# A change to a kernel

A Trainium2 kernel in Tile for eight cores. Each change is traced through the code before it is run; then its result is given, and at the end why.

## The inputs

From the reference program:

~~~python
kernel_name = 'mk_conv_seq_d1_conv_nhwc192_7ff0d2'
~~~

The reference program's inputs, by name, type and shape, before any split over the cores:

~~~text
x: bfloat16 [16, 64, 64, 192]
L0_conv_g1: bfloat16 [192]
L0_conv_b1: bfloat16 [192]
L0_conv_w_qkv: bfloat16 [192, 576]
L0_conv_b_qkv: bfloat16 [576]
L0_conv_rel_pos: bfloat16 [6, 15, 15]
L0_conv_w_proj: bfloat16 [192, 192]
L0_conv_b_proj: bfloat16 [192]
L0_conv_g2: bfloat16 [192]
L0_conv_b2: bfloat16 [192]
L0_conv_w_mlp1: bfloat16 [192, 768]
L0_conv_b_mlp1: bfloat16 [768]
L0_conv_w_mlp2: bfloat16 [768, 192]
L0_conv_b_mlp2: bfloat16 [192]
~~~

## The kernel

This version passes the check below. Lines that stand in the diff are not repeated here, as marked.

~~~python
# ... lines 1 to 3 stand in the diff
import concourse.tile as tile
BF = mybir.dt.bfloat16
F32 = mybir.dt.float32
ACTF = mybir.ActivationFunctionType
ALU = mybir.AluOpType
AX = mybir.AxisListType
ENG = mybir.EngineType
NST = 16
def input_shard_spec():
    return {"x": (("core_a", "core_b", "hbm"), None, None, None)}
def host_tables():
    ident = np.eye(128, dtype=np.float32)
    permf = np.zeros((128, 128), np.float32)
    for c in range(8):
        for gg in range(2):
            for pr in range(8):
                permf[pr * 16 + (2 * c + gg + 1) % 16, c * 16 + gg * 8 + pr] = 1
    permb = np.zeros((128, 128), np.float32)
    for w in range(2):
        for s in range(4):
            for gg in range(2):
                for pr in range(8):
                    permb[w * 64 + s * 16 + gg * 8 + pr, s * 32 + pr * 4 + 2 * w + gg] = 1
    p = np.arange(128)
    lo_r = ((p & 7) < 4).astype(np.float32)
    lo_c = (((p >> 3) & 1) == 0).astype(np.float32)
    w1 = (p >= 64)
    msk = np.stack([lo_r, 1 - lo_r, np.where(w1, lo_c, 1), np.where(w1, 1 - lo_c, 1)], 1).astype(np.float32)
    permr = np.zeros((128, 128), np.float32)
    for w in range(2):
        for s in range(4):
# ... lines 35 to 41 stand in the diff
    out = outs[0][:, :, :, :]
    g1, b1 = ins["L0_conv_g1"], ins["L0_conv_b1"]
    w_qkv, b_qkv = ins["L0_conv_w_qkv"], ins["L0_conv_b_qkv"]
    rel_pos = ins["L0_conv_rel_pos"]
    w_proj, b_proj = ins["L0_conv_w_proj"], ins["L0_conv_b_proj"]
# ... lines 47 to 343 stand in the diff
~~~

## The check

Each version is built for the chip and then run in the instruction-level simulator with its race detector on. The run must end, and the outputs must be finite and agree with the reference within bounds. A version can fail by a data race, a semaphore race, a deadlock, NaN or inf, wrong values, a read of memory that it has not written, or a refusal by the build. The simulator fills memory that was never written with NaN and refuses most reads of bytes that still belong to an earlier tile. Tile gives a tile its slot at its first write; tiles of one tag take their slots in the order in which the code first writes them, while other ready work may be reordered; a deadlock over slots is found when the kernel is built.

## Change 1, to the kernel above

~~~diff
--- before.py
+++ after.py
@@ -1,3 +1,5 @@
+from contextlib import ExitStack
+import ml_dtypes
 import numpy as np
 from concourse import mybir, bass
 from concourse.libnrt import PhysicalAddress, get_dma_mask_from_physical, logical_to_physical_core_id
@@ -35,7 +37,7 @@
             for gg in range(2):
                 for pr in range(8):
                     permr[(7 - 4 * gg - s) * 8 + 7 - pr, w * 64 + s * 16 + gg * 8 + pr] = 1
-    return np.concatenate([ident, permf, permb, permr, msk], 1)
+    return np.concatenate([ident, permf, permb, permr], 1).astype(ml_dtypes.bfloat16), msk
 def kernel(tc, ins, outs):
     nc = tc.nc
     x = ins["x"][:, :, :, :]
@@ -47,297 +49,352 @@
     g2, b2 = ins["L0_conv_g2"], ins["L0_conv_b2"]
     w_m1, b_m1 = ins["L0_conv_w_mlp1"], ins["L0_conv_b_mlp1"]
     w_m2, b_m2 = ins["L0_conv_w_mlp2"], ins["L0_conv_b_mlp2"]
-    from contextlib import ExitStack
     with ExitStack() as es:
         es.enter_context(nc.allow_non_contiguous_dma(reason="small parameter vectors"))
         es.enter_context(nc.allow_low_precision("bf16 activations"))
+        es.enter_context(tc.manual_schedule())
         pers = es.enter_context(tc.tile_pool(name="pers", bufs=1))
         dpool = es.enter_context(tc.tile_pool(name="dram", bufs=1, space=bass.MemoryType.DRAM))
+        wk = es.enter_context(tc.tile_pool(name="wk", bufs=2))
         land = [dpool.tile([7, 128, 768], BF, name=f"land{i}") for i in range(NST)]
-        xt = []
+        xt = [pers.tile([128, 768], BF, name=f"x{i}") for i in range(NST)]
         def rows(i):
             b, r = divmod(i, 8)
             if r < 7:
                 return [(0, 128, b, 8 * r + 4, 8)]
             return [(0, 64, b, 60, 4), (64, 64, b, 0, 4)]
         def load(i):
-            t = pers.tile([128, 768], BF, name=f"x{i}")
             for p0, n, b, r0, nr in rows(i):
-                nc.sync.dma_start(out=t[p0:p0 + n, :], in_=x[b, r0:r0 + nr, :, :].rearrange("r (g s) c -> (r g) (s c)", s=4))
-            xt.append(t)
+                nc.sync.dma_start(out=xt[i][p0:p0 + n, :], in_=x[b, r0:r0 + nr, :, :].rearrange("r (g s) c -> (r g) (s c)", s=4))
+        perm_h, msk_h = host_tables()
+        perm_d = nc.inline_tensor(perm_h, name="host_tables_0")
+        msk_d = nc.inline_tensor(msk_h, name="host_tables_1")
+        one_d = nc.inline_tensor(np.ones((1, NST * 1024), ml_dtypes.bfloat16), name="host_tables_2")
+        perms = pers.tile([128, 512], BF, name="perms")
+        wq = pers.tile([96, 2, 576], BF, name="wq")
+        vecs = pers.tile([96, 4, 2], BF, name="vecs")
+        bq = pers.tile([96, 6], BF, name="bq")
+        wp = pers.tile([97, 2, 192], BF, name="wp")
+        bpr = pers.tile([1, 192], BF, name="bpr")
+        msk = pers.tile([128, 4], F32, name="msk")
+        relr = pers.tile([64, 6, 120], BF, name="relr")
+        w1 = pers.tile([96, 2, 768], BF, name="w1")
+        bm1 = pers.tile([128, 6], BF, name="bm1")
+        w2 = pers.tile([128, 6, 192], BF, name="w2")
+        b2bc = pers.tile([128, 192], BF, name="b2bc")
+        aTa = pers.tile([97, NST, 2, 512], BF, name="aTa")
+        aT = [aTa[:, i] for i in range(NST)]
+        def half(v):
+            return v[:].rearrange("(a p) -> p a", p=96)
         load(0)
-        tab_d = nc.inline_tensor(host_tables(), name="host_tables_0")
-        tab = pers.tile([128, 516], F32, name="tab")
-        nc.scalar.dma_start(out=tab[:], in_=tab_d[:, :])
-        wq = pers.tile([96, 2, 576], BF, name="wq")
         nc.scalar.dma_start(out=wq[:], in_=w_qkv[:, :].rearrange("(a p) n -> p a n", p=96))
-        vecs = pers.tile([96, 4, 2], BF, name="vecs")
-        for k, v in enumerate((g1, b1, g2, b2)):
-            nc.scalar.dma_start(out=vecs[:, k, :], in_=v[:].rearrange("(a p) -> p a", p=96))
-        bq = pers.tile([96, 6], BF, name="bq")
-        nc.scalar.dma_start(out=bq[:], in_=b_qkv[:].rearrange("(a p) -> p a", p=96))
-        wp = pers.tile([97, 2, 192], BF, name="wp")
-        nc.scalar.dma_start(out=wp[0:96, :, :], in_=w_proj[:, :].rearrange("(a p) n -> p a n", p=96))
-        bpr = pers.tile([1, 192], BF, name="bpr")
-        nc.scalar.dma_start(out=bpr[:], in_=b_proj[:].unsqueeze(0))
+        nc.scalar.dma_start(out=vecs[:, 0, :], in_=half(g1))
+        nc.scalar.dma_start(out=vecs[:, 1, :], in_=half(b1))
+        nc.scalar.dma_start(out=bq[:], in_=half(b_qkv))
+        nc.sync.dma_start(out=perms[:], in_=perm_d[:, :])
         load(1)
-        relr = pers.tile([64, 6, 120], BF, name="relr")
         rp = rel_pos[:, :, :]
         for cj in range(8):
             src = bass.AP(rp.tensor, rp.offset + cj, [[15, 8], [225, 6], [1, 113]])
-            nc.gpsimd.dma_start(out=relr[8 * cj:8 * cj + 8, :, 0:113], in_=src)
+            nc.sync.dma_start(out=relr[8 * cj:8 * cj + 8, :, 0:113], in_=src)
         load(2)
+        nc.sync.dma_start(out=msk[:], in_=msk_d[:, :])
         load(3)
-        w1 = pers.tile([96, 2, 768], BF, name="w1")
-        nc.sync.dma_start(out=w1[:], in_=w_m1[:, :].rearrange("(a p) n -> p a n", p=96))
-        bm1 = pers.tile([128, 6], BF, name="bm1")
-        nc.sync.dma_start(out=bm1[:], in_=b_m1[:].rearrange("(a p) -> p a", p=128))
-        w2 = pers.tile([128, 6, 192], BF, name="w2")
-        nc.sync.dma_start(out=w2[:], in_=w_m2[:, :].rearrange("(a p) n -> p a n", p=128))
-        b2bc = pers.tile([128, 192], BF, name="b2bc")
-        nc.sync.dma_start(out=b2bc[:], in_=b_m2[:].partition_broadcast(128))
+        nc.sync.dma_start(out=wp[0:96, :, :], in_=w_proj[:, :].rearrange("(a p) n -> p a n", p=96))
+        nc.sync.dma_start(out=bpr[:], in_=b_proj[:].unsqueeze(0))
+        nc.sync.dma_start(out=aTa[96:97, :, :, :], in_=one_d[:, :].rearrange("p (i a n) -> p i a n", i=NST, a=2))
         for i in range(4, NST):
             load(i)
-        perms = pers.tile([128, 512], BF, name="perms")
-        nc.vector.tensor_copy(perms[:], tab[:, 0:512])
+        nc.sync.dma_start(out=vecs[:, 2, :], in_=half(g2))
+        nc.sync.dma_start(out=vecs[:, 3, :], in_=half(b2))
+        nc.sync.dma_start(out=w1[:], in_=w_m1[:, :].rearrange("(a p) n -> p a n", p=96))
+        nc.sync.dma_start(out=bm1[:], in_=b_m1[:].rearrange("(a p) -> p a", p=128))
+        nc.sync.dma_start(out=w2[:], in_=w_m2[:, :].rearrange("(a p) n -> p a n", p=128))
+        nc.sync.dma_start(out=b2bc[:], in_=b_m2[:].partition_broadcast(128))
         ident, permf, permb, permr = (perms[:, 128 * k:128 * k + 128] for k in range(4))
         vecf = pers.tile([96, 4, 2], F32, name="vecf")
-        nc.vector.tensor_copy(vecf[:], vecs[:])
         wqs = pers.tile([96, 2, 576], BF, name="wqs")
         w1s = pers.tile([96, 2, 768], BF, name="w1s")
-        for a in range(2):
-            nc.vector.tensor_scalar(wqs[:, a, :], wq[:, a, :], vecf[:, 0, a:a + 1], None, ALU.mult)
         qkb = pers.tile([96, 6], F32, name="qkb")
         bm1f = pers.tile([128, 6], F32, name="bm1f")
         bvb = pers.tile([96, 2], BF, name="bvb")
-        with tc.tile_pool(name="ps0", bufs=1, space=bass.MemoryType.PSUM) as ps0:
-            pq = ps0.tile([96, 6], F32, name="pq")
+        mhalf = pers.tile([128, 4], F32, name="mhalf")
+        nc.gpsimd.memset(mhalf[:], -0.5)
+        EB = [pers.tile([128, 3, 4, 2, 64], BF, name=f"eb{k}") for k in range(2)]
+        NV = 3
+        V = [pers.tile([128, 4, 6, 33], BF, name=f"v{i}") for i in range(NV)]
+        for v in V:
+            nc.gpsimd.memset(v[:, :, :, 32:33], 1.0)
+        zr = pers.tile([128, NST, 24], F32, name="zr")
+        ot = [pers.tile([128, 768], BF, name=f"o{i}") for i in range(NST)]
+        S = {}
+        def setup_qkv(ps):
+            nc.vector.tensor_copy(vecf[:, 0:2, :], vecs[:, 0:2, :])
+            for a in range(2):
+                nc.vector.tensor_scalar(wqs[:, a, :], wq[:, a, :], vecf[:, 0, a:a + 1], None, ALU.mult)
+            pq = ps.tile([96, 6], F32, name="pq", tag="mm", bufs=3)
             for m in range(6):
                 for a in range(2):
                     nc.tensor.matmul(pq[:, m:m + 1], wq[:, a, 96 * m:96 * m + 96], vecs[:, 1, a:a + 1], start=(a == 0), stop=(a == 1))
             nc.vector.tensor_tensor(qkb[:], pq[:], bq[:], ALU.add)
+        def setup_bias(ps):
+            relj = ps.tile([128, 6, 128], F32, name="relj", tag="sc", bufs=1)
+            for k in range(3):
+                nc.tensor.matmul(relj[:, 2 * k:2 * k + 2, 0:113], permr[0:64, :], relr[:, 2 * k:2 * k + 2, 0:113], start=True, stop=True)
+            e0, e1, f0, f1 = (wk.tile([128, 6, 64], BF, name=f"e{k}", tag=f"e{k}", bufs=1) for k in range(4))
+            for h in range(6):
+                for s in range(4):
+                    nc.scalar.activation(e0[:, h, s * 16:s * 16 + 16].rearrange("p (g r) -> p g r", g=2),
+                                         relj[:, h, 0:120].rearrange("p (r k) -> p r k", k=15)[:, :, s:8:4].rearrange("p r g -> p g r"), ACTF.Exp)
+            cols = "p h (s a r) -> p (h s) a r"
+            rws = "p h (s a r) -> p (h s) a r"
+            for dst, src, r, col in ((e1, e0, 8, 2), (f0, e0, 4, 0), (f1, e1, 4, 0)):
+                d = dst[:].rearrange("p h (q a r) -> p (h q) a r", a=2, r=r)
+                s_ = src[:].rearrange("p h (q a r) -> p (h q) a r", a=2, r=r)
+                for v in range(2):
+                    nc.gpsimd.tensor_scalar(d[:, :, v, :], s_[:, :, v, :], msk[:, col + v:col + v + 1], None, ALU.mult)
+            for k, (lo, hi) in enumerate(((e0, e1), (f0, f1))):
+                for t in range(4):
+                    srcT = hi if t == 3 else lo
+                    nc.gpsimd.tensor_copy(EB[k][:, :, t, :, :], srcT[:].rearrange("p (b a) i -> p a b i", b=2))
+        def setup_proj(ps):
             nc.vector.tensor_copy(bvb[:], qkb[:, 4:6])
-            pb = ps0.tile([1, 192], F32, name="pb")
+            pb = ps.tile([1, 192], F32, name="pb", tag="mm", bufs=3)
             for a in range(2):
                 nc.tensor.matmul(pb[:], bvb[:, a:a + 1], wp[0:96, a, :], start=(a == 0), stop=(a == 1))
-            bo = pers.tile([1, 192], F32, name="bo")
+            bo = wk.tile([1, 192], F32, name="bo", tag="bo", bufs=1)
             nc.vector.tensor_tensor(bo[:], pb[:], bpr[:], ALU.add)
-            boh = pers.tile([1, 2, 192], BF, name="boh")
+            boh = wk.tile([1, 2, 192], BF, name="boh", tag="boh", bufs=1)
             nc.vector.tensor_copy(boh[:, 0, :], bo[:])
             nc.vector.tensor_tensor(boh[:, 1, :], bo[:], boh[:, 0, :], ALU.subtract)
             nc.vector.tensor_copy(wp[96:97, :, :], boh[:])
+        def setup_mlp(ps):
+            nc.vector.tensor_copy(vecf[:, 2:4, :], vecs[:, 2:4, :])
             for a in range(2):
-                nc.vector.tensor_scalar(w1s[:, a, :], w1[:, a, :], vecf[:, 2, a:a + 1], None, ALU.mult)
-            pm = ps0.tile([128, 6], F32, name="pm")
+                nc.gpsimd.tensor_scalar(w1s[:, a, :], w1[:, a, :], vecf[:, 2, a:a + 1], None, ALU.mult)
+            pm = ps.tile([128, 6], F32, name="pm", tag="mm", bufs=3)
             for m in range(6):
                 for a in range(2):
                     nc.tensor.matmul(pm[:, m:m + 1], w1[:, a, 128 * m:128 * m + 128], vecs[:, 3, a:a + 1], start=(a == 0), stop=(a == 1))
             nc.vector.tensor_tensor(bm1f[:], pm[:], bm1[:], ALU.add)
-        EB = [pers.tile([128, 3, 4, 2, 64], BF, name=f"eb{k}") for k in range(2)]
-        e0 = pers.tile([128, 6, 64], BF, name="e0")
-        e1 = pers.tile([128, 6, 64], BF, name="e1")
-        f0 = pers.tile([128, 6, 64], BF, name="f0")
-        f1 = pers.tile([128, 6, 64], BF, name="f1")
-        with tc.tile_pool(name="psr", bufs=1, space=bass.MemoryType.PSUM) as psr:
-            relj = psr.tile([128, 6, 128], F32, name="relj")
-            for k in range(3):
-                nc.tensor.matmul(relj[:, 2 * k:2 * k + 2, 0:113], permr[0:64, :], relr[:, 2 * k:2 * k + 2, 0:113], start=True, stop=True)
-            for h in range(6):
-                for s in range(4):
-                    nc.scalar.activation(e0[:, h, s * 16:s * 16 + 16].rearrange("p (g r) -> p g r", g=2),
-                                         relj[:, h, 0:120].rearrange("p (r k) -> p r k", k=15)[:, :, s:8:4].rearrange("p r g -> p g r"), ACTF.Exp)
-        def mask_cols(dst, src):
-            d = dst[:].rearrange("p h (s a r) -> p (h s) a r", a=2, r=8)
-            s_ = src[:].rearrange("p h (s a r) -> p (h s) a r", a=2, r=8)
-            for v in range(2):
-                nc.vector.tensor_scalar(d[:, :, v, :], s_[:, :, v, :], tab[:, 514 + v:515 + v], None, ALU.mult)
-        def mask_rows(dst, src):
-            d = dst[:].rearrange("p h (q a r) -> p (h q) a r", a=2, r=4)
-            s_ = src[:].rearrange("p h (q a r) -> p (h q) a r", a=2, r=4)
-            for v in range(2):
-                nc.vector.tensor_scalar(d[:, :, v, :], s_[:, :, v, :], tab[:, 512 + v:513 + v], None, ALU.mult)
-        mask_cols(e1, e0)
-        mask_rows(f0, e0)
-        mask_rows(f1, e1)
-        for k, (lo, hi) in enumerate(((e0, e1), (f0, f1))):
-            for t in range(4):
-                srcT = hi if t == 3 else lo
-                nc.vector.tensor_copy(EB[k][:, :, t, :, :], srcT[:].rearrange("p (b a) i -> p a b i", b=2))
-        NV = 3
-        V = [pers.tile([128, 4, 6, 33], BF, name=f"v{i}") for i in range(NV)]
-        for v in V:
-            nc.vector.memset(v[:, :, :, 32:33], 1.0)
-        aT = [pers.tile([97, 2, 512], BF, name=f"at{i}") for i in range(NST)]
-        for a in aT:
-            nc.vector.memset(a[96:97, :, :], 1.0)
-        zr = pers.tile([128, NST, 24], F32, name="zr")
-        ot = [pers.tile([128, 768], BF, name=f"o{i}") for i in range(NST)]
-        wk = es.enter_context(tc.tile_pool(name="wk", bufs=2))
-        ps = es.enter_context(tc.tile_pool(name="ps", bufs=1, space=bass.MemoryType.PSUM))
-        def layernorm(src, name):
-            st = wk.tile([128, 4, 6], F32, name=f"st_{name}", tag="st", bufs=3)
-            mv = wk.tile([128, 4, 2], F32, name=f"mv_{name}", tag="mv", bufs=3)
-            rs = wk.tile([128, 4], F32, name=f"rs_{name}", tag="rs", bufs=3)
-            xn = wk.tile([128, 4, 192], BF, name=f"xn_{name}", tag="xn", bufs=3)
+        def ln_stats(key, src):
+            st = wk.tile([128, 4, 6], F32, name="st", tag="st")
+            mv = wk.tile([128, 4, 2], F32, name="mv", tag="mv")
+            ve = wk.tile([128, 4], F32, name="ve", tag="ve")
+            rs = wk.tile([128, 4], F32, name="rs", tag="rs")
+            nm = wk.tile([128, 4], F32, name="nm", tag="nm")
+            nb = wk.tile([128, 4], F32, name="nb", tag="nb")
             for s in range(4):
                 nc.vector.bn_stats(st[:, s, :], src[:, s, :])
             for s in range(4):
                 nc.vector.bn_aggr(mv[:, s, :], st[:, s, :])
-            ve = wk.tile([128, 4], F32, name=f"ve_{name}", tag="ve", bufs=3)
             nc.gpsimd.tensor_scalar(ve[:], mv[:, :, 1], 1e-5, None, ALU.add)
             nc.gpsimd.tensor_tensor(rs[:], ve[:], mhalf[:], ALU.pow)
+            nc.gpsimd.tensor_scalar(nm[:], mv[:, :, 0], -1.0, None, ALU.mult)
+            nc.gpsimd.tensor_tensor(nb[:], nm[:], rs[:], ALU.mult)
+            S[key] = (src, mv, rs, nb)
+        def ln_apply(key, on_act):
+            src, mv, rs, nb = S.pop(key)
+            xn = wk.tile([128, 4, 192], BF, name="xn", tag="xn")
             for s in range(4):
-                nc.vector.tensor_scalar(xn[:, s, :], src[:, s, :], mv[:, s, 0:1], rs[:, s:s + 1], ALU.subtract, ALU.mult)
-            return xn
-        mhalf = pers.tile([128, 4], F32, name="mhalf")
-        nc.gpsimd.memset(mhalf[:], -0.5)
-        st_ = {}
-        def stage_a(i):
-            xs = xt[i][:].rearrange("p (s c) -> p s c", s=4)
-            xn = layernorm(xs, "a")
-            pt = ps.tile([96, 2, 512], BF, name="pt", tag="pt", bufs=1)
-            for a in range(2):
-                pv = pt[:, a, :].rearrange("p (c s q) -> p c s q", c=8, s=4)
-                for s in range(4):
-                    nc.tensor.transpose(pv[:, :, s, :], xn[:, s, 96 * a:96 * a + 96], permf)
-            hT = wk.tile([96, 2, 512], BF, name="hT", tag="hT")
-            nc.vector.tensor_copy(hT[:], pt[:])
-            qk = wk.tile([96, 4, 512], BF, name="qk", tag="qk")
-            for m in range(4):
-                pm_ = ps.tile([96, 512], F32, name="pqk", tag="mm", bufs=4)
+                if s >= 4 - on_act:
+                    nc.scalar.activation(xn[:, s, :], src[:, s, :], ACTF.Identity, bias=nb[:, s:s + 1], scale=rs[:, s:s + 1])
+                else:
+                    nc.vector.tensor_scalar(xn[:, s, :], src[:, s, :], mv[:, s, 0:1], rs[:, s:s + 1], ALU.subtract, ALU.mult)
+            S[key] = xn
+        def xs_of(i):
+            return xt[i][:].rearrange("p (s c) -> p s c", s=4)
+        with tc.tile_pool(name="psa", bufs=1, space=bass.MemoryType.PSUM) as ps:
+            def a_fwd(i):
+                xn = S.pop(("a", i))
+                pt = ps.tile([96, 2, 512], BF, name="pt", tag="pt", bufs=2)
                 for a in range(2):
-                    nc.tensor.matmul(pm_[:], wqs[:, a, 96 * m:96 * m + 96], hT[:, a, :], start=(a == 0), stop=(a == 1))
-                if m % 2 == 0:
-                    nc.scalar.activation(qk[:, m, :], pm_[:], ACTF.Identity, bias=qkb[:, m:m + 1])
-                else:
-                    nc.vector.tensor_scalar(qk[:, m, :], pm_[:], qkb[:, m:m + 1], None, ALU.add)
-            v = V[i % NV]
-            for th in range(2):
-                pv_ = ps.tile([128, 2, 192], F32, name="pv", tag="mm", bufs=4)
-                for tt in range(2):
-                    t = 2 * th + tt
+                    pv = pt[:, a, :].rearrange("p (c s q) -> p c s q", c=8, s=4)
+                    for s in range(4):
+                        nc.tensor.transpose(pv[:, :, s, :], xn[:, s, 96 * a:96 * a + 96], permf)
+                hT = wk.tile([96, 2, 512], BF, name="hT", tag="hT")
+                nc.vector.tensor_copy(hT[:], pt[:])
+                S["h", i] = hT
+            def a_qkv(i):
+                hT = S.pop(("h", i))
+                qk = wk.tile([96, 4, 512], BF, name="qk", tag="qk")
+                for m in (0, 2, 1, 3):
+                    pm_ = ps.tile([96, 512], F32, name="pqk", tag="mm", bufs=3)
                     for a in range(2):
-                        nc.tensor.matmul(pv_[:, tt, :], hT[:, a, 128 * t:128 * t + 128], wqs[:, a, 384:576], start=(a == 0), stop=(a == 1))
-                dst = v[:, 2 * th:2 * th + 2, :, 0:32]
-                src = pv_[:].rearrange("p t (h d) -> p t h d", h=6)
-                nc.scalar.activation(dst, src, ACTF.Copy)
-            st_[i] = (qk, v)
-        def stage_b(i):
-            qk, v = st_[i]
-            sc = ps.tile([128, 3, 4, 2, 64], F32, name="sc", tag="sc", bufs=1)
-            for t in range(4):
-                for hb in range(2):
-                    for hh in range(3):
-                        for w in range(2):
-                            c0 = (2 * t + w) * 64
-                            nc.tensor.matmul(sc[64 * w:64 * w + 64, hh, t, hb, :],
-                                             qk[32 * hh:32 * hh + 32, 2 + hb, c0:c0 + 64],
-                                             qk[32 * hh:32 * hh + 32, hb, c0:c0 + 64], start=True, stop=True,
-                                             tile_position=(32 * hh, 64 * w))
-            pe = wk.tile([128, 3, 4, 2, 64], BF, name="pe", tag="pe")
-            nc.scalar.activation(pe[:], sc[:], ACTF.Exp, scale=float(32 ** -0.5))
-            pp = wk.tile([128, 3, 4, 2, 64], BF, name="pp", tag="pp")
-            nc.vector.tensor_tensor(pp[:], pe[:], EB[1 if i % 8 == 7 else 0][:], ALU.mult)
-            st_[i] = (v, pp)
-        def stage_c(i):
-            v, pp = st_.pop(i)
-            po = [ps.tile([128, 2, 6, 33], F32, name=f"po{k}", tag="mm", bufs=4) for k in range(2)]
-            for ph in range(2):
-                for tt in range(2):
-                    for h in range(6):
-                        hb, hh = divmod(h, 3)
-                        for w in range(2):
-                            k = w ^ ph
-                            t = 2 * k + tt
-                            nc.tensor.matmul(po[k][64 * w:64 * w + 64, tt, h, :],
-                                             pp[64 * w:64 * w + 64, hh, t, hb, :],
-                                             v[64 * w:64 * w + 64, t, h, :], start=True, stop=True,
-                                             tile_position=(64 * w, 64 * w))
-            at = wk.tile([128, 4, 192], BF, name="atk", tag="atk")
-            for k in range(2):
-                z = zr[:, i, 12 * k:12 * k + 12]
-                nc.vector.reciprocal(z, po[k][:, :, :, 32])
-                zz = z.rearrange("p (t h) -> p t h", t=2)
-                nc.vector.tensor_tensor(at[:, 2 * k:2 * k + 2, :].rearrange("p t (h d) -> p t h d", h=6),
-                                        po[k][:, :, :, 0:32], zz.unsqueeze(3).to_broadcast([128, 2, 6, 32]), ALU.mult)
-            pt = ps.tile([96, 2, 512], BF, name="pt", tag="pt", bufs=1)
-            for a in range(2):
-                pv = pt[:, a, :].rearrange("p (q g) -> p q g", g=16)
+                        nc.tensor.matmul(pm_[:], wqs[:, a, 96 * m:96 * m + 96], hT[:, a, :], start=(a == 0), stop=(a == 1))
+                    if m != 2:
+                        nc.scalar.activation(qk[:, m, :], pm_[:], ACTF.Identity, bias=qkb[:, m:m + 1])
+                    else:
+                        nc.vector.tensor_scalar(qk[:, m, :], pm_[:], qkb[:, m:m + 1], None, ALU.add)
+                v = V[i % NV]
+                for th in range(2):
+                    pv_ = ps.tile([128, 2, 192], F32, name="pv", tag="mm", bufs=3)
+                    for tt in range(2):
+                        t = 2 * th + tt
+                        for a in range(2):
+                            nc.tensor.matmul(pv_[:, tt, :], hT[:, a, 128 * t:128 * t + 128], wqs[:, a, 384:576], start=(a == 0), stop=(a == 1))
+                    nc.scalar.activation(v[:, 2 * th:2 * th + 2, :, 0:32], pv_[:].rearrange("p t (h d) -> p t h d", h=6), ACTF.Copy)
+                S["q", i] = (qk, v)
+            def a_scores(i):
+                qk, v = S.pop(("q", i))
+                sc = ps.tile([128, 3, 4, 2, 64], F32, name="sc", tag="sc", bufs=1)
                 for t in range(4):
-                    nc.tensor.transpose(pv[:, :, 4 * t:4 * t + 4], at[:, t, 96 * a:96 * a + 96], permb)
-            d = aT[i][0:96, :, :].rearrange("p a (q g) -> p (a q) g", g=16)
-            s_ = pt[:].rearrange("p a (q g) -> p (a q) g", g=16)
-            nc.scalar.activation(d[:, :, 1:16], s_[:, :, 0:15], ACTF.Copy)
-            nc.scalar.activation(d[:, :, 0:1], s_[:, :, 15:16], ACTF.Copy)
-        for step in range(NST + 2):
-            if step >= 2:
-                stage_c(step - 2)
-            if 1 <= step <= NST:
-                stage_b(step - 1)
-            if step < NST:
-                stage_a(step)
-        def stage_d(i):
-            xs = xt[i][:].rearrange("p (s c) -> p s c", s=4)
-            xm = wk.tile([128, 4, 192], BF, name="xm", tag="xm", bufs=3)
-            for th in range(2):
-                pp_ = ps.tile([128, 2, 192], F32, name="ppr", tag="mm", bufs=4)
-                for tt in range(2):
-                    s = 2 * th + tt
+                    for hb in range(2):
+                        for hh in range(3):
+                            for w in range(2):
+                                c0 = (2 * t + w) * 64
+                                nc.tensor.matmul(sc[64 * w:64 * w + 64, hh, t, hb, :],
+                                                 qk[32 * hh:32 * hh + 32, 2 + hb, c0:c0 + 64],
+                                                 qk[32 * hh:32 * hh + 32, hb, c0:c0 + 64], start=True, stop=True,
+                                                 tile_position=(32 * hh, 64 * w))
+                pe = wk.tile([128, 3, 4, 2, 64], BF, name="pe", tag="pe")
+                nc.scalar.activation(pe[:], sc[:], ACTF.Exp, scale=float(32 ** -0.5))
+                S["s", i] = (v, pe)
+            def a_table(i):
+                v, pe = S.pop(("s", i))
+                pp = wk.tile([128, 3, 4, 2, 64], BF, name="pp", tag="pp")
+                nc.vector.tensor_tensor(pp[:], pe[:], EB[1 if i % 8 == 7 else 0][:], ALU.mult)
+                S["t", i] = (v, pp)
+            def a_pv(i):
+                v, pp = S.pop(("t", i))
+                po = [ps.tile([128, 2, 6, 33], F32, name=f"po{k}", tag="mm", bufs=3) for k in range(2)]
+                for ph in range(2):
+                    for tt in range(2):
+                        for h in range(6):
+                            hb, hh = divmod(h, 3)
+                            for w in range(2):
+                                k = w ^ ph
+                                t = 2 * k + tt
+                                nc.tensor.matmul(po[k][64 * w:64 * w + 64, tt, h, :],
+                                                 pp[64 * w:64 * w + 64, hh, t, hb, :],
+                                                 v[64 * w:64 * w + 64, t, h, :], start=True, stop=True,
+                                                 tile_position=(64 * w, 64 * w))
+                at = wk.tile([128, 4, 192], BF, name="atk", tag="atk")
+                for k in range(2):
+                    z = zr[:, i, 12 * k:12 * k + 12]
+                    nc.vector.reciprocal(z, po[k][:, :, :, 32])
+                    zz = z.rearrange("p (t h) -> p t h", t=2)
+                    nc.vector.tensor_tensor(at[:, 2 * k:2 * k + 2, :].rearrange("p t (h d) -> p t h d", h=6),
+                                            po[k][:, :, :, 0:32], zz.unsqueeze(3).to_broadcast([128, 2, 6, 32]), ALU.mult)
+                S["p", i] = at
+            def a_back(i):
+                at = S.pop(("p", i))
+                pt = ps.tile([96, 2, 512], BF, name="pt", tag="pt", bufs=2)
+                for a in range(2):
+                    pv = pt[:, a, :].rearrange("p (q g) -> p q g", g=16)
+                    for t in range(4):
+                        nc.tensor.transpose(pv[:, :, 4 * t:4 * t + 4], at[:, t, 96 * a:96 * a + 96], permb)
+                d = aT[i][0:96, :, :].rearrange("p a (q g) -> p (a q) g", g=16)
+                s_ = pt[:].rearrange("p a (q g) -> p (a q) g", g=16)
+                nc.scalar.activation(d[:, :, 1:16], s_[:, :, 0:15], ACTF.Copy)
+                nc.scalar.activation(d[:, :, 0:1], s_[:, :, 15:16], ACTF.Copy)
+            ok = lambda i: 0 <= i < NST
+            ln_stats(("a", 0), xs_of(0))
+            setup_qkv(ps)
+            for k in range(1, NST + 5):
+                if ok(k - 1):
+                    ln_apply(("a", k - 1), 2)
+                if k == 1:
+                    setup_bias(ps)
+                if ok(k - 2):
+                    a_fwd(k - 2)
+                if ok(k - 3):
+                    a_scores(k - 3)
+                if ok(k):
+                    ln_stats(("a", k), xs_of(k))
+                if ok(k - 4):
+                    a_pv(k - 4)
+                if ok(k - 5):
+                    a_back(k - 5)
+                if ok(k - 3):
+                    a_table(k - 3)
+                if ok(k - 2):
+                    a_qkv(k - 2)
+                if k == 3:
+                    setup_proj(ps)
+                if k == 5:
+                    setup_mlp(ps)
+        with tc.tile_pool(name="psb", bufs=1, space=bass.MemoryType.PSUM) as ps:
+            def b_proj(i):
+                xs = xs_of(i)
+                xm = wk.tile([128, 4, 192], BF, name="xm", tag="xm")
+                for th in range(2):
+                    pp_ = ps.tile([128, 2, 192], F32, name="ppr", tag="mm", bufs=3)
+                    for tt in range(2):
+                        s = 2 * th + tt
+                        for a in range(2):
+                            nc.tensor.matmul(pp_[:, tt, :], aT[i][:, a, 128 * s:128 * s + 128], wp[:, a, :], start=(a == 0), stop=(a == 1))
+                    nc.vector.tensor_tensor(xm[:, 2 * th:2 * th + 2, :], pp_[:], xs[:, 2 * th:2 * th + 2, :], ALU.add)
+                ln_stats(("b", i), xm)
+                xb = wk.tile([128, 4, 192], BF, name="xb", tag="xb", bufs=4)
+                nc.gpsimd.tensor_tensor(xb[:], xm[:], b2bc[:].unsqueeze(1).to_broadcast([128, 4, 192]), ALU.add)
+                S["x", i] = xb
+            def b_fwd(i):
+                xn = S.pop(("b", i))
+                pt = ps.tile([96, 2, 512], BF, name="pt", tag="pt", bufs=1)
+                for a in range(2):
+                    for s in range(4):
+                        nc.tensor.transpose(pt[:, a, 128 * s:128 * s + 128], xn[:, s, 96 * a:96 * a + 96], ident)
+                hT = wk.tile([96, 2, 512], BF, name="hT2", tag="hT")
+                nc.vector.tensor_copy(hT[:], pt[:])
+                S["h", i] = hT
+            def b_up(i):
+                hT = S.pop(("h", i))
+                gl = wk.tile([128, 6, 512], BF, name="gl", tag="gl")
+                for m in range(6):
+                    pg = ps.tile([128, 512], F32, name="pg", tag="pg", bufs=4)
                     for a in range(2):
-                        nc.tensor.matmul(pp_[:, tt, :], aT[i][:, a, 128 * s:128 * s + 128], wp[:, a, :], start=(a == 0), stop=(a == 1))
-                nc.vector.tensor_tensor(xm[:, 2 * th:2 * th + 2, :], pp_[:], xs[:, 2 * th:2 * th + 2, :], ALU.add)
-            xn = layernorm(xm, "d")
-            xb = wk.tile([128, 4, 192], BF, name="xb", tag="xb", bufs=3)
-            nc.gpsimd.tensor_tensor(xb[:], xm[:], b2bc[:].unsqueeze(1).to_broadcast([128, 4, 192]), ALU.add)
-            pt = ps.tile([96, 2, 512], BF, name="pt", tag="pt", bufs=1)
-            for a in range(2):
-                for s in range(4):
-                    nc.tensor.transpose(pt[:, a, 128 * s:128 * s + 128], xn[:, s, 96 * a:96 * a + 96], ident)
-            hT = wk.tile([96, 2, 512], BF, name="hT2", tag="hT")
-            nc.vector.tensor_copy(hT[:], pt[:])
-            st_[i] = (hT, xb)
-        def stage_e(i):
-            hT, xb = st_.pop(i)
-            gl = wk.tile([128, 6, 512], BF, name="gl", tag="gl")
-            for m in range(6):
-                pg = ps.tile([128, 512], F32, name="pg", tag="mm", bufs=4)
-                for a in range(2):
-                    nc.tensor.matmul(pg[:], w1s[:, a, 128 * m:128 * m + 128], hT[:, a, :], start=(a == 0), stop=(a == 1))
-                nc.scalar.activation(gl[:, m, :], pg[:], ACTF.Gelu, bias=bm1f[:, m:m + 1])
-            o = ot[i][:].rearrange("p (s c) -> p s c", s=4)
-            for th in range(2):
-                p2 = ps.tile([128, 2, 192], F32, name="p2", tag="mm", bufs=4)
-                for tt in range(2):
-                    s = 2 * th + tt
-                    for m in range(6):
-                        nc.tensor.matmul(p2[:, tt, :], gl[:, m, 128 * s:128 * s + 128], w2[:, m, :], start=(m == 0), stop=(m == 5))
-                nc.vector.tensor_tensor(o[:, 2 * th:2 * th + 2, :], p2[:], xb[:, 2 * th:2 * th + 2, :], ALU.add)
-        for step in range(NST + 1):
-            if step >= 1:
-                stage_e(step - 1)
-            if step < NST:
-                stage_d(step)
-        with tc.collective(replica_groups=[list(range(8))], shared_outs=[l[:] for l in land], sems=NST) as cc:
-            for arm in tc.SwitchCoreId([ENG.Pool, ENG.SP], n=256):
-                rank = arm.logical % 8
-                base = arm.logical - rank
-                ph0 = logical_to_physical_core_id(base, arm.node_id_4)
-                if rank == 0:
-                    tot = 0
-                    for r in range(1, 8):
-                        phr = logical_to_physical_core_id(base + r, arm.node_id_4)
-                        tot += get_dma_mask_from_physical(phr, ph0).bit_count()
-                    cc.wait_entry_barrier(synchronizes=[land[0][:]])
-                else:
-                    pa = PhysicalAddress.from_phys(ph0, node_id=arm.node_id_4)
-                    mask = get_dma_mask_from_physical(arm.pa.phys, ph0)
-                for i in range(NST):
-                    if rank:
-                        cc.remote_dma(land[i][rank - 1], ot[i][:], remote_sem=cc.sems[i],
-                                      pid=pa.pnc, routing_id=pa.rid, dma_engine_mask=mask)
-                    else:
-                        cc.wait_inc(cc.sems[i], tot, acquire=[land[i][:]])
-                        for p0, n, b, r0, nr in rows(i):
-                            nc.sync.dma_start(out=out[b, r0:r0 + nr, :, :].rearrange("r (g s) c -> (r g) (s c)", s=4), in_=ot[i][p0:p0 + n, :])
-                            dst = out[2:16, r0:r0 + nr, :, :].rearrange("(k b) r (g s) c -> k b (r g) (s c)", b=2, s=4)[:, b]
-                            nc.sync.dma_start(out=dst, in_=land[i][:, p0:p0 + n, :])
+                        nc.tensor.matmul(pg[:], w1s[:, a, 128 * m:128 * m + 128], hT[:, a, :], start=(a == 0), stop=(a == 1))
+                    nc.scalar.activation(gl[:, m, :], pg[:], ACTF.Gelu, bias=bm1f[:, m:m + 1])
+                S["g", i] = gl
+            def b_down(i):
+                gl, xb = S.pop(("g", i)), S.pop(("x", i))
+                o = ot[i][:].rearrange("p (s c) -> p s c", s=4)
+                for th in range(2):
+                    p2 = ps.tile([128, 2, 192], F32, name="p2", tag="mm", bufs=3)
+                    for tt in range(2):
+                        s = 2 * th + tt
+                        for m in range(6):
+                            nc.tensor.matmul(p2[:, tt, :], gl[:, m, 128 * s:128 * s + 128], w2[:, m, :], start=(m == 0), stop=(m == 5))
+                    nc.vector.tensor_tensor(o[:, 2 * th:2 * th + 2, :], p2[:], xb[:, 2 * th:2 * th + 2, :], ALU.add)
+            with tc.collective(replica_groups=[list(range(8))], shared_outs=[l[:] for l in land], sems=NST) as cc:
+                state = {"open": False}
+                def gather(send, store):
+                    for arm in tc.SwitchCoreId([ENG.Pool, ENG.SP], n=256):
+                        rank = arm.logical % 8
+                        base = arm.logical - rank
+                        ph0 = logical_to_physical_core_id(base, arm.node_id_4)
+                        if rank == 0:
+                            if not ok(store):
+                                continue
+                            i = store
+                            tot = 0
+                            for r in range(1, 8):
+                                phr = logical_to_physical_core_id(base + r, arm.node_id_4)
+                                tot += get_dma_mask_from_physical(phr, ph0).bit_count()
+                            if i == 0:
+                                cc.wait_entry_barrier(synchronizes=[land[0][:]])
+                            cc.wait_inc(cc.sems[i], tot, acquire=[land[i][:]])
+                            for p0, n, b, r0, nr in rows(i):
+                                nc.sync.dma_start(out=out[b, r0:r0 + nr, :, :].rearrange("r (g s) c -> (r g) (s c)", s=4), in_=ot[i][p0:p0 + n, :])
+                                dst = out[2:16, r0:r0 + nr, :, :].rearrange("(k b) r (g s) c -> k b (r g) (s c)", b=2, s=4)[:, b]
+                                nc.sync.dma_start(out=dst, in_=land[i][:, p0:p0 + n, :])
+                        elif ok(send):
+                            pa = PhysicalAddress.from_phys(ph0, node_id=arm.node_id_4)
+                            cc.remote_dma(land[send][rank - 1], ot[send][:], remote_sem=cc.sems[send],
+                                          pid=pa.pnc, routing_id=pa.rid,
+                                          dma_engine_mask=get_dma_mask_from_physical(arm.pa.phys, ph0))
+                for k in range(NST + 6):
+                    if ok(k - 2):
+                        b_fwd(k - 2)
+                    if ok(k - 1):
+                        ln_apply(("b", k - 1), 0)
+                    if ok(k):
+                        b_proj(k)
+                    if ok(k - 2):
+                        b_up(k - 2)
+                    if ok(k - 3):
+                        b_down(k - 3)
+                    if k >= 4:
+                        gather(k - 4, k - 5)
+                gather(NST, NST - 1)
~~~

### Trace

1. The diff by hunk.
 - Imports: `ExitStack` and `ml_dtypes` move to the top.
 - `host_tables` returns a bf16 [128,512] array and an fp32 [128,4] mask.
 - Setup: `tc.manual_schedule()`, pool `wk` opened early, `xt` made at once, one `aTa` [97,16,2,512], DMAs reordered onto sync, ones row filled from `one_d`.
 - Setup arithmetic splits into `setup_qkv`, `setup_bias`, `setup_proj`, `setup_mlp`, using tags `mm` and `sc`.
 - Layernorm splits into `ln_stats` and `ln_apply`, with an ACT path.
 - The attention phase becomes six stages in pool `psa`.
 - The MLP phase becomes four stages in pool `psb`.
 - The collective moves inside the MLP loop as `gather(send, store)`, called once per trip and once after the loop.

2. Tables. `perms` is a BF tile loaded from a bf16 array, so the sync DMA has no cast. `msk` is fp32 on both sides. The old columns 512+v and 514+v become `col` 0 and 2: `(e1, e0, 8, 2)` is the column mask, `(f0, e0, 4, 0)` and `(f1, e1, 4, 0)` the row masks. They match the removed functions.

3. Is row 96 of `aTa` written? `one_d` holds 16·1024 = 16384 values and the target `aTa[96:97]` holds 16·2·512 = 16384. `a_back` writes rows 0:96, and `b_proj` reads all 97 after both. `wp` rows 0:96 come by DMA and row 96 from `setup_proj` at k == 3, before phase B. The read is covered.

4. `relr` now loads through sync, which cannot cast. The other parameters already went through sync or scalar into BF tiles, and no printed line gives `rel_pos` another dtype. The largest index is 7 + 7·15 + 5·225 + 112 = 1349, the last of 1350. `relj` is read at 15r + s + 4g, at most 112, inside the 113 written columns.

5. PSUM. `psa`: `pt` is 2048 bytes with 2 slots, `sc` 6144 bytes (3 banks), `mm` 3 slots: 2 + 3 + 3 = 8 banks. `relj` (3072 bytes) fits the `sc` slot, and its pairs at 0, 1024 and 2048 bytes cross no bank. In `sc`, the hh stride is 4·2·64·4 = 2048 bytes, so each row tile has its own bank. `psb`: `pt` 1, `mm` 3, `pg` 4 = 8. Both fit exactly.

6. GpSimd operands: the masks, `EB` copies, `w1s`, `nm` and `nb` are all in SBUF. No PSUM tile reaches that engine. The ACT form of the norm is x·rs + nb with nb = −mean·rs, which equals (x − mean)·rs.

7. Slots in phase A; does any tag need a third slot?
 - Trip k orders: apply(k−1), fwd(k−2), scores(k−3), stats(k), pv(k−4), back(k−5), table(k−3), qkv(k−2).
 - `xn`: k−1 and k−2 live, 2 slots. `atk`: k−4 and k−5, 2 slots. `pp(k−3)` is written after `pp(k−4)` is read. `qk(k−2)` follows the read of `qk(k−3)`.
 - `mv`, `rs` and `nb` of k follow the apply of k−1.
 - `V[i % 3]` is read at trip i+4 and rewritten by i+3 at trip i+5.
 - First trips: k = 1 applies 0 and builds `EB`; k = 2 runs fwd(0) and qkv(0); k = 3 scores(0) and table(0). Last: k = 20 runs back(15).
 Each slot's earlier accessors stand earlier in the code, so program order gives no cycle.

8. Slots in phase B. `xb` has 4: at trip k, `b_proj(k)` writes before `b_down(k-3)` reads, so k, k−1, k−2, k−3 are live, exactly 4. `gl`: k−2 and k−3, 2 slots. `xm(k)` follows the read of `xm(k−1)`. `ot[i]` is finished at trip i+3 and first sent at i+4. Also sound.

9. Space in bytes per partition, roughly: x 24576, o 24576, `aTa` 32768, weights and tables about 30 KiB, then `wk` about 60 KiB. The sum is well below 208 KiB.

10. Now the collective. The former code visited each i once: one `cc.wait_inc(cc.sems[i], tot, ...)` on rank 0 against one `remote_dma` from each peer. The new code runs `for k in range(NST + 6)`, k = 0..21, with `if k >= 4: gather(k - 4, k - 5)`, then `gather(NST, NST - 1)`.
 - k = 4: `gather(0, -1)`; peers send 0, rank 0 takes `continue`.
 - k = 5: `gather(1, 0)`; rank 0 meets the entry barrier, then waits on `sems[0]`.
 - k = 12: `gather(8, 7)`.
 - k = 19: `gather(15, 14)`; peers send 15, the last send.
 - k = 20: `gather(16, 15)`; `ok(16)` is false, rank 0 waits on `sems[15]` and stores tile 15.
 - k = 21: `gather(17, 16)`; every arm is empty.
 - after the loop: `gather(16, 15)` again.
 So store 15 is reached twice. Is there a guard? `state = {"open": False}` is never read, and `if not ok(store)` lets 15 through. Nothing closes it.

11. What does the second wait meet? `sems[15]` receives `tot` increments, the engine counts of seven peers' single send. `ok(send)` is false for send = 16 at k = 20 and after the loop, and for 17 at k = 21, so no peer raises it again. The first call consumes `tot`. The name `wait_inc` and its argument, a number of increments, read as a wait for that many further increments; the second then needs 2·`tot`, which never arrives, and rank 0 stalls. If the wait were against an absolute value, it would pass at once and the repeated stores would rewrite equal data. The body of `wait_inc` is not printed and the Trainium skill does not say, so the first reading rests on the call's name.

12. Other points in the collective. Sends read `ot[send]` after `b_down` wrote it a trip earlier. Landing rows are per rank and per i, so no slot is reused. The barrier precedes the first wait on rank 0, as before. Empty arms on some trips have no printed rule against them.

13. Weighing. The compute pipeline closes: its tightest place, `xb` with exactly four live tiles, is held by `bufs=4`. The certain irregularity is the repeated `gather(…, 15)`: two waits of `tot` on `sems[15]` against one set of sends. The likeliest consequence is that rank 0 waits for increments nobody makes, so a hang is forecast; an absolute-value wait would leave it harmless.

Verdict before the run: it deadlocks (chance of passing: 24 in 100).

### Result

The version deadlocked.

~~~text
concourse.bass_interp.DeadlockException: Deadlock detected!
 Core 0 deadlocked waiting for Sem96 (barrier_Pool_Activation_PE_DVE_SP_gather), sem=3 is_ge 4 in instruction I-39361
 Core 0 deadlocked waiting for Sem97 (barrier_Pool_Activation_PE_DVE_SP_release), sem=0 is_ge 1 in instruction I-39353
~~~

## Trying a fix

Step 10 found the repeated `gather(16, 15)`; step 11's first reading holds: the count on `sems[15]` is announced twice and sent once. The message shows core 0, likely rank 0, short one barrier arrival: Sem96 at 3 of 4, Sem97 still 0. Ending the loop at k = 19 leaves one call.

~~~diff
--- before.py
+++ after.py
@@ -385,5 +385,5 @@
                                           pid=pa.pnc, routing_id=pa.rid,
                                           dma_engine_mask=get_dma_mask_from_physical(arm.pa.phys, ph0))
-                for k in range(NST + 6):
+                for k in range(NST + 4):
                     if ok(k - 2):
                         b_fwd(k - 2)
~~~

Trips k = 4 to 19 send tiles 0 to 15 and store 0 to 14; the call after the loop stores 15. Each `sems[i]` is then announced once against one set of sends. The last `b_down` runs at k = 18, so no compute is lost, and no slot or byte is added. The message never names the unmet wait, so a second stall, or a race that the deadlock hid, remains possible. Chance of passing: 80 in 100.

The patched version passed the check.

The run confirms that one announcement per tile against one set of sends ends the stall; it does not show which wait held the missing engine, and the patched version was not run on a chip. The patch cures the fault and gives up only the surplus trips k = 20 and 21. A once-only guard through the unread `state` would be another place to mend.

## Why change 1 failed

Rule, from the tools' settled facts: by default `cc.wait_inc` executes nothing. It announces a count, this core's later accesses of the `acquire=` buffer wait for it, and announced counts add up. The kernel's end waits for every announced count.

Before the change, one loop `for i in range(NST)` held both the announcement and the send, so each index met each side once.

A chip would be harmed too, since the count is short there as well: the Trainium skill (Debugging Trainium Hangs) lists unsatisfiable semaphore waits among the causes of kernel-level hangs.

The trace in hindsight. Steps 10 and 11 decided it: store 15 is reached twice, with one set of sends.

Step 10 is false where "rank 0 waits on `sems[15]`", and likewise for `sems[0]`: `cc.wait_inc` holds no engine; the following stores from `land[i]` wait. Step 11 is false in "The first call consumes `tot`": nothing is consumed; the two announcements add up. The try's "step 11's first reading holds" is right for the sum, not for that mechanism.

Step 11's choice between an added count and an absolute value was a guess from the call's name, as it admitted. The rule above settles it for the added count.

Step 12's remark on empty arms is borne out for arms empty on one side: the patched version passes with an empty arm for rank 0 at k = 4 and empty arms for the peers in the call after the loop. The switch at k = 21, empty in every arm, went with the patch, so the passing run does not test it. Step 13 repeats the misreading in "two waits of `tot`": they are two announcements. Step 1's "called once per trip" holds only from k = 4, as step 10 lists. Its "move to the top" holds for `ExitStack` alone: the import of `ml_dtypes` is new.

To carry over. When a collective's per-tile announce and send move into a software-pipelined loop with a call after it, list every index on which each side's guard is true, through the last trip and the tail call. The counts announced on a semaphore add up, so the sends must supply the sum of the announced counts.
